# A change to a kernel

A Trainium2 kernel in Tile for eight cores. Each change is traced through the code before it is run; then its result is given, and at the end why.

## The inputs

From the reference program:

~~~python
kernel_name = 'mk_adj_preln_d2_adj_512_3f3451'
def setup_float32(seed: int = 0):
    np.random.seed(seed)
    _w = jnp.asarray
    def _rec_inputs():
        import jax
        import jax.numpy as jnp
        _gk = jax.random.key(0)
        x = -0.0002928 + 1 * jax.random.normal(jax.random.fold_in(_gk, 1), (32, 512, 512), jnp.float32)
        _a = jax.random.bernoulli(jax.random.fold_in(_gk, 2), 0.0078125, (512, 512))
        _af = _a.astype(jnp.float32)
        adj = _af
        return x, adj
    x, adj = _rec_inputs()
    def _L0_gnn_setup():
        import jax, jax.numpy as jnp
        import numpy as np
        B, N, D, H = (4, 2048, 512, 8)
        HD = D // H
        key = jax.random.key(0)
        ks = jax.random.split(key, 10)
        x = jax.random.normal(ks[0], (B, N, D), dtype=jnp.float32)
        adj = (jax.random.uniform(ks[1], (N, N)) < 0.1).astype(jnp.float32)
        s = 1.0 / np.sqrt(D)
        Wq = jax.random.normal(ks[2], (D, D), dtype=jnp.float32) * s
        Wk = jax.random.normal(ks[3], (D, D), dtype=jnp.float32) * s
        Wv = jax.random.normal(ks[4], (D, D), dtype=jnp.float32) * s
        Wo = jax.random.normal(ks[5], (D, D), dtype=jnp.float32) * s
        bq = jnp.zeros((D,), jnp.float32)
        bk = jnp.zeros((D,), jnp.float32)
        bv = jnp.zeros((D,), jnp.float32)
        bo = jnp.zeros((D,), jnp.float32)
        return {'x': x, 'adj': adj, 'Wq': Wq, 'bq': bq, 'Wk': Wk, 'bk': bk, 'Wv': Wv, 'bv': bv, 'Wo': Wo, 'bo': bo}
    _L0_gnn_all = _L0_gnn_setup()
    _L0_gnn_in = {k: v for k, v in _L0_gnn_all.items() if k in ('Wq', 'bq', 'Wk', 'bk', 'Wv', 'bv', 'Wo', 'bo', )}
    del _L0_gnn_all
    def _L1_gnn_setup():
        import jax, jax.numpy as jnp
        import numpy as np
        ALPHA = 0.2
        key = jax.random.key(0)
        k0, k1, k2, k3 = jax.random.split(key, 4)
        B, N, C, F = (64, 1024, 512, 512)
        x = jax.random.normal(k0, (B, N, C), dtype=jnp.float32)
        W = jax.random.normal(k1, (C, F), dtype=jnp.float32) * (1.414 / np.sqrt(C + F))
        a = jax.random.normal(k2, (2 * F, 1), dtype=jnp.float32) * (1.414 / np.sqrt(2 * F + 1))
        beta = jnp.ones((1,), dtype=jnp.float32)
        mask = (jax.random.uniform(k3, (N, N)) < 0.3).astype(jnp.float32)
        return {'x': x, 'W': W, 'a': a, 'beta': beta, 'mask': mask}
    _L1_gnn_all = _L1_gnn_setup()
    _L1_gnn_in = {k: v for k, v in _L1_gnn_all.items() if k in ('W', 'a', 'beta', )}
    del _L1_gnn_all
    return {
        "x": x,
        "adj": adj,
        "L0_gnn_Wq": _L0_gnn_in["Wq"],
        "L0_gnn_bq": _L0_gnn_in["bq"],
        "L0_gnn_Wk": _L0_gnn_in["Wk"],
        "L0_gnn_bk": _L0_gnn_in["bk"],
        "L0_gnn_Wv": _L0_gnn_in["Wv"],
        "L0_gnn_bv": _L0_gnn_in["bv"],
        "L0_gnn_Wo": _L0_gnn_in["Wo"],
        "L0_gnn_bo": _L0_gnn_in["bo"],
        "L1_gnn_W": _L1_gnn_in["W"],
        "L1_gnn_a": _L1_gnn_in["a"],
        "L1_gnn_beta": _L1_gnn_in["beta"],
    }
def setup_inputs():
    return {k: jnp.asarray(v).astype(jnp.bfloat16) for k, v in setup_float32(0).items()}
~~~

## The kernel

This version passes the check below.

~~~python
from contextlib import ExitStack
import concourse.bass as bass
import concourse.tile as tile
from concourse import mybir
from concourse.replica_groups import get_cc_xor_peer_info
F32 = mybir.dt.float32
BF = mybir.dt.bfloat16
ACT = mybir.ActivationFunctionType
ALU = mybir.AluOpType
PSUM = bass.MemoryType.PSUM
B, N, D, H, HD = 4, 512, 512, 8, 64
R_MIN, R_MAX = 1.0e-30, 1.0e30
MM, TR = 1.05, 0.27
POOL_HEADS = ((0, 1), (2, 1))
T = 4
def input_shard_spec():
    return {"x": (("core_a", "core_b", "hbm"), None, None)}
def kernel(tc, ins, outs):
    nc = tc.nc
    out = outs[0]
    x_d = ins["x"]
    with (
        tc.tile_pool(name="const", bufs=1) as cst,
        tc.tile_pool(name="work", bufs=2) as wk,
        tc.tile_pool(name="small", bufs=4) as sm,
        tc.tile_pool(name="gath", bufs=1, space=bass.MemoryType.DRAM) as gp,
        tc.tile_pool(name="ps", bufs=2, space=PSUM) as ps,
    ):
        def mm_ps(shape=(128, 512), dt=F32, name="mm"):
            return ps.tile(list(shape), dt, tag="mm", bufs=4, name=name)
        nc.scalar.preload_act_table_set("natural_log_exp_and_others")
        xs = []
        for b in range(B):
            xt = cst.tile([128, T, D], BF, name=f"x{b}")
            xs.append(xt)
        for t in range(0, T, 2):
            nc.sync.dma_start(out=xs[0][:, t : t + 2, :], in_=x_d[0].rearrange("(t p) d -> p t d", t=T)[:, t : t + 2, :])
        def wload(key, eng):
            w = cst.tile([128, T, D], BF, name="w_" + key)
            eng.dma_start(out=w[:], in_=ins[key].rearrange("(t p) d -> p t d", p=128))
            return w
        wv = wload("L0_gnn_Wv", nc.scalar)
        adjT = cst.tile([128, T, N], BF, name="adjT")
        nc.sync.dma_start_transpose(out=adjT[:], in_=ins["adj"][:, :])
        wq = wload("L0_gnn_Wq", nc.sync)
        wk_ = wload("L0_gnn_Wk", nc.sync)
        cols = cst.tile([128, 3, T], BF, name="cols")
        for i, key in enumerate(("L0_gnn_bq", "L0_gnn_bk", "L0_gnn_bv")):
            nc.sync.dma_start(out=cols[:, i, :], in_=ins[key].rearrange("(t p) -> p t", p=128))
        nc.sync.dma_start(out=xs[1][:], in_=x_d[1].rearrange("(t p) d -> p t d", t=T))
        wo = wload("L0_gnn_Wo", nc.sync)
        w1 = wload("L1_gnn_W", nc.sync)
        nc.sync.dma_start(out=xs[2][:], in_=x_d[2].rearrange("(t p) d -> p t d", t=T))
        nc.sync.dma_start(out=xs[3][:], in_=x_d[3].rearrange("(t p) d -> p t d", t=T))
        w1T = wk.tile([128, T, D], BF, tag="E2", bufs=1, name="w1T")
        nc.sync.dma_start_transpose(out=w1T[:], in_=ins["L1_gnn_W"][:, :])
        bo_b = cst.tile([128, D], BF, name="bo_b")
        nc.sync.dma_start(out=bo_b[:], in_=ins["L0_gnn_bo"][:].unsqueeze(0).to_broadcast([128, D]))
        acol = cst.tile([128, 2, T], BF, name="acol")
        nc.sync.dma_start(out=acol[:], in_=ins["L1_gnn_a"].rearrange("(k t p) one -> p k (t one)", k=2, p=128))
        beta_b = cst.tile([128, 1], BF, name="beta_b")
        nc.sync.dma_start(out=beta_b[:], in_=ins["L1_gnn_beta"][:].unsqueeze(0).to_broadcast([128, 1]))
        ident = cst.tile([128, 128], BF, name="ident")
        nc.gpsimd.memset(ident[:], 1.0)
        nc.gpsimd.affine_select(
            out=ident[:], in_=ident[:], pattern=[[-1, 128]], compare_op=ALU.is_equal, fill=0.0, base=0, channel_multiplier=1
        )
        ones = cst.tile([128, 128], BF, name="ones")
        nc.vector.memset(ones[:], 1.0)
        eps = cst.tile([128, 1], F32, name="eps")
        nc.vector.memset(eps[:], 1e-5)
        colsf = cst.tile([128, 3, T], F32, name="colsf")
        betaf = cst.tile([128, 1], F32, name="betaf")
        Rall = cst.tile([128, B, H + 1, T], F32, name="Rall")
        maskT = cst.tile([128, T, N], BF, name="maskT")
        ne8 = cst.tile([128, N], BF, name="ne8")
        emp = cst.tile([128, N], BF, name="emp")
        def prep_adj():
            nc.vector.tensor_copy(colsf[:], cols[:])
            nc.vector.tensor_copy(betaf[:], beta_b[:])
            dg = mm_ps()
            for tk in range(T):
                nc.tensor.matmul(dg[:], ones[:], adjT[:, tk, :], start=tk == 0, stop=tk == T - 1)
            nc.vector.tensor_scalar(ne8[:], dg[:], 0.5, 0.125, ALU.is_ge, ALU.mult)
            nc.vector.tensor_scalar(emp[:], dg[:], 0.5, None, ALU.is_lt)
            for tk in range(T):
                nc.vector.tensor_tensor(maskT[:, tk, :], adjT[:, tk, :], emp[:], ALU.max)
        bo2 = cst.tile([128, D], F32, name="bo2")
        wa = cst.tile([128, T, 2], BF, name="wa")
        wa1b = cst.tile([128, T, 128], BF, name="wa1b")
        def prep_late():
            bvb = cst.tile([128, T, 128], BF, name="bvb")
            for t in range(T):
                nc.vector.tensor_copy(bvb[:, t, :], cols[:, 2, t : t + 1].to_broadcast([128, 128]))
            p = mm_ps()
            for t in range(T):
                nc.tensor.matmul(p[:], bvb[:, t, :], wo[:, t, :], start=t == 0, stop=t == T - 1)
            nc.vector.tensor_tensor(bo2[:], p[:], bo_b[:], ALU.add)
            yield MM
            p = mm_ps((128, T, 2))
            for ct in range(T):
                for ft in range(T):
                    nc.tensor.matmul(
                        p[:, ct, :], w1T[:, ft, ct * 128 : (ct + 1) * 128], acol[:, :, ft], start=ft == 0, stop=ft == T - 1
                    )
            nc.vector.tensor_copy(wa[:], p[:])
            for t in range(T):
                nc.vector.tensor_copy(wa1b[:, t, :], wa[:, t, 0:1].to_broadcast([128, 128]))
            yield
        ov = out.rearrange("(r b) (t p) d -> b p r t d", b=B, t=T)
        nsend = [0]
        held = ExitStack()
        cc = None
        def send(b, t0, w, y):
            sem = cc.sems[nsend[0]]
            nsend[0] += 1
            last = b == B - 1
            for arm in tc.SwitchCoreId([mybir.EngineType.Pool, mybir.EngineType.SP]):
                lr = arm.logical
                r = lr % 8
                base = lr - r
                nd = arm.node_id_4
                if last:
                    region = G3[:, t0 // w]
                else:
                    region = G[b][t0 // w]
                if r:
                    pi = get_cc_xor_peer_info(lr, r, node_id_4=nd)
                    dst = region[:, r - 1, :] if last else region[r - 1]
                    cc.remote_dma(
                        dst,
                        y[:, t0 : t0 + w, :].rearrange("p t d -> p (t d)"),
                        remote_sem=sem,
                        pid=pi.peer_pid,
                        routing_id=pi.peer_routing_id,
                        dma_engine_mask=pi.peer_dma_mask,
                    )
                else:
                    cc.wait_entry_barrier(synchronizes=[region])
                    tot = sum(
                        get_cc_xor_peer_info(base + k, k, node_id_4=nd).peer_dma_mask.bit_count() for k in range(1, 8)
                    )
                    nc.sync.dma_start(out=ov[b, :, 0, t0 : t0 + w, :], in_=y[:, t0 : t0 + w, :])
                    cc.wait_inc(sem, tot, acquire=[region])
                    if last:
                        nc.sync.dma_start(
                            out=ov[b, :, 1:8, t0 : t0 + w, :], in_=region.rearrange("p r (t d) -> p r t d", t=w)
                        )
                    else:
                        for t in range(w):
                            nc.sync.dma_start(
                                out=ov[b, :, 1:8, t0 + t, :].rearrange("p r d -> r p d"),
                                in_=region[:, :, t * D : (t + 1) * D],
                            )
        def ln_parts(n=T):
            st = sm.tile([128, T, 6], F32, tag="st", name="st")
            mv = sm.tile([128, T, 2], F32, tag="mv", name="mv")
            ve = sm.tile([128, T], F32, tag="ve", name="ve")
            rs = sm.tile([128, T], F32, tag="rs", name="rs")
            def stats(src, t):
                nc.vector.bn_stats(st[:, t, :], src[:, t, :])
                nc.vector.bn_aggr(mv[:, t, :], st[:, t, :])
            def rstd(sl):
                nc.scalar.activation(ve[:, sl], mv[:, sl, 1], ACT.Ln, bias=eps[:])
                nc.scalar.activation(rs[:, sl], ve[:, sl], ACT.Exp, scale=-0.5)
                return rs, mv
            def norm(src, dst, t):
                nc.vector.tensor_scalar(
                    dst[:, t, :], src[:, t, :], mv[:, t, 0:1], rs[:, t : t + 1], ALU.subtract, ALU.mult
                )
            return stats, rstd, norm
        def layernorm(src, dst):
            stats, rstd, norm = ln_parts()
            for t in range(T):
                stats(src, t)
            rstd(slice(0, T))
            for t in range(T):
                norm(src, dst, t)
        def layernorm_fine(src, dst, dstT):
            stats, rstd, norm = ln_parts()
            for t in range(T):
                stats(src, t)
                rstd(slice(t, t + 1))
                norm(src, dst, t)
                if dstT is not None:
                    transpose_token(dst, dstT[:, t], t, True)
        def transpose_block(src, dst, dt, relu):
            p = mm_ps((128, T, 128), BF)
            for t in range(T):
                nc.tensor.transpose(p[:, t, :], src[:, t, dt * 128 : (dt + 1) * 128], ident[:])
            f = ACT.Relu if relu else ACT.Copy
            nc.scalar.activation(dst[:, dt, :], p[:].rearrange("p a b -> p (a b)"), f)
        def transpose_token(src, dst, t, relu):
            p = mm_ps((128, T, 128), BF)
            for dt in range(T):
                nc.tensor.transpose(p[:, dt, :], src[:, t, dt * 128 : (dt + 1) * 128], ident[:])
            f = ACT.Relu if relu else ACT.Copy
            nc.scalar.activation(dst, p[:], f)
        def project(out_ps, lhs, rhs):
            for dt in range(T):
                nc.tensor.matmul(out_ps, lhs(dt), rhs(dt), start=dt == 0, stop=dt == T - 1)
        hTs = [cst.tile([128, T, T, 128], BF, name=f"hT{b}") for b in range(B)]
        def layernorm_relu(src, dst):
            stats, rstd, norm = ln_parts()
            for t in range(T):
                stats(src, t)
            rs, mv = rstd(slice(0, T))
            nm = sm.tile([128, T], F32, tag="nm", name="nm")
            nc.vector.scalar_tensor_tensor(nm[:], mv[:, :, 0], -1.0, rs[:], ALU.mult, ALU.mult)
            for t in range(T):
                nc.scalar.activation(dst[:, t, :], src[:, t, :], ACT.Relu, bias=nm[:, t : t + 1], scale=rs[:, t : t + 1])
        def transpose_dma(dst, src):
            nc.sync.dma_start_transpose(
                out=dst[:].rearrange("p a b c -> p (a b) c"), in_=src[:].rearrange("p t d -> p (t d)")
            )
        def early_hT(b):
            hn = wk.tile([128, T, D], BF, tag="hn", bufs=2, name="hn")
            layernorm_relu(xs[b], hn)
            transpose_dma(hTs[b], hn)
        st_a = {}
        st_o = {}
        def stage_a(b):
            hT = hTs[b]
            if b == 0:
                hn = wk.tile([128, T, D], BF, tag="hn", bufs=2, name="hn")
                layernorm_fine(xs[b], hn, hT)
                yield 4 * TR
            else:
                yield 0
                for dt in range(T):
                    yield 0
            QT = wk.tile([128, T, N], BF, tag="QT", name="QT")
            KT = wk.tile([128, T, N], BF, tag="KT", name="KT")
            V = wk.tile([128, T, H, HD + 1], BF, tag="V", name="V")
            st_a[b] = (QT, KT, V)
            nc.gpsimd.memset(V[:, :, :, HD : HD + 1], 1.0)
            def q_unit(m):
                sl = slice(m * 128, (m + 1) * 128)
                p = mm_ps()
                project(p[:], lambda dt: wq[:, dt, sl], lambda dt: hT[:, :, dt, :])
                nc.vector.scalar_tensor_tensor(QT[:, m, :], p[:], colsf[:, 0, m : m + 1], ne8[:], ALU.add, ALU.mult)
            def k_unit(m):
                sl = slice(m * 128, (m + 1) * 128)
                p = mm_ps()
                project(p[:], lambda dt: wk_[:, dt, sl], lambda dt: hT[:, :, dt, :])
                nc.scalar.activation(KT[:, m, :], p[:], ACT.Identity, bias=colsf[:, 1, m : m + 1])
            def v_unit(t):
                sl = slice(t * 128, (t + 1) * 128)
                p = mm_ps()
                project(p[:], lambda dt: hT[:, t, dt, :], lambda dt: wv[:, dt, :])
                nc.scalar.activation(V[:, t, :, 0:HD], p[:].rearrange("p (h d) -> p h d", h=H), ACT.Copy)
            if b == 0:
                for t in range(T):
                    v_unit(t)
                yield 4 * MM
                prep_adj()
                for m in range(2):
                    q_unit(m)
                    k_unit(m)
                yield 4 * MM
            else:
                q_unit(0)
                yield MM
                k_unit(0)
                yield MM
                for t in range(T):
                    v_unit(t)
                    yield MM
                q_unit(1)
                yield MM
                k_unit(1)
                yield MM
            for m in (2, 3):
                q_unit(m)
                yield MM
                k_unit(m)
                yield MM
        def stage_b(b):
            QT, KT, V = st_a[b]
            O = wk.tile([128, T, D], BF, tag="O", name="O")
            st_o[b] = O
            P = {}
            def score(i):
                m, kt = divmod(i, T)
                if kt == 0:
                    P[m] = wk.tile([128, 2, T, N], BF, tag="P", bufs=3, name="P")
                s = ps.tile([128, 2, N], F32, tag="s", bufs=2, name="s")
                for a in range(2):
                    sl = slice(a * 64, a * 64 + 64)
                    nc.tensor.matmul(
                        s[:, a, :], KT[sl, m, kt * 128 : (kt + 1) * 128], QT[sl, m, :], start=True, stop=True
                    )
                nc.scalar.activation(P[m][:, :, kt, :], s[:], ACT.Exp)
                if kt == T - 1:
                    for a in range(2):
                        eng = nc.gpsimd if (m, a) in POOL_HEADS else nc.vector
                        mi = eng.tensor_tensor(P[m][:, a], P[m][:, a], maskT[:], ALU.mult)
                        if (m, a) == POOL_HEADS[-1]:
                            with tc.issue_after(mi.ins):
                                for t in range(T):
                                    nc.gpsimd.tensor_tensor(xs[b][:, t, :], xs[b][:, t, :], bo2[:], ALU.add)
            def av(h):
                m, a = divmod(h, 2)
                o = mm_ps((128, T, HD + 1))
                for qt in range(T):
                    for kt in range(T):
                        nc.tensor.matmul(
                            o[:, qt, :],
                            P[m][:, a, kt, qt * 128 : (qt + 1) * 128],
                            V[:, kt, h, :],
                            start=kt == 0,
                            stop=kt == T - 1,
                        )
                nc.vector.reciprocal(Rall[:, b, h, :], o[:, :, HD])
                nc.vector.tensor_tensor(
                    O[:, :, h * HD : (h + 1) * HD],
                    o[:, :, 0:HD],
                    Rall[:, b, h, :].unsqueeze(2).to_broadcast([128, T, HD]),
                    ALU.mult,
                )
            return score, av
        def stage_c(b):
            last = b == B - 1
            by_dma = b < 3
            O = st_o[b]
            OT = wk.tile([128, T, T, 128], BF, tag="OT", bufs=1, name="OT")
            if by_dma:
                transpose_dma(OT, O)
                yield 0
            else:
                for t in range(T):
                    transpose_token(O, OT[:, t], t, False)
                    yield TR
            x2 = xs[b]
            for t in range(T):
                p = mm_ps()
                project(p[:], lambda dt: OT[:, t, dt, :], lambda dt: wo[:, dt, :])
                nc.vector.tensor_tensor(x2[:, t, :], p[:], x2[:, t, :], ALU.add)
                yield MM
            hx = wk.tile([128, T, D], BF, tag="hn", bufs=2, name="hx")
            hxT = wk.tile([128, T, T, 128], BF, tag="hxT", bufs=1, name="hxT")
            if b < 2:
                layernorm_relu(x2, hx)
                transpose_dma(hxT, hx)
                yield 0
            else:
                if last:
                    layernorm_fine(x2, hx, None)
                else:
                    layernorm(x2, hx)
                yield 0
                for t in range(T):
                    transpose_token(hx, hxT[:, t], t, True)
                    yield TR
            s2p = mm_ps((128, T, 2))
            for t in range(T):
                project(s2p[:, t, :], lambda dt: hxT[:, t, dt, :], lambda dt: wa[:, dt, :])
            s2 = sm.tile([128, T, 2], F32, tag="s2", name="s2")
            nc.vector.tensor_copy(s2[:], s2p[:])
            s1p = mm_ps()
            project(s1p[:], lambda dt: wa1b[:, dt, :], lambda dt: hxT[:, :, dt, :])
            E = wk.tile([128, T, N], BF, tag="E", name="E")
            E2 = wk.tile([128, T, N], BF, tag="E2", bufs=1, name="E2")
            for t in range(T):
                nc.vector.scalar_tensor_tensor(E[:, t, :], s1p[:], s2[:, t, 1:2], adjT[:, t, :], ALU.add, ALU.mult)
                if last:
                    nc.vector.tensor_scalar(E2[:, t, :], E[:, t, :], 0.2, None, ALU.mult)
                    nc.vector.tensor_tensor(E[:, t, :], E[:, t, :], E2[:, t, :], ALU.max)
                    nc.scalar.activation(E[:, t, :], E[:, t, :], ACT.Exp)
            if not last:
                nc.vector.tensor_scalar(E2[:], E[:], 0.2, None, ALU.mult)
                nc.vector.tensor_tensor(E[:], E[:], E2[:], ALU.max)
                nc.scalar.activation(E[:], E[:], ACT.Exp)
            yield MM
            hh = wk.tile([128, T, D], BF, tag="hh", bufs=1, name="hh")
            bh = wk.tile([128, T, D], BF, tag="bh", bufs=1, name="bh")
            for t in range(T):
                p = mm_ps()
                project(p[:], lambda dt: hxT[:, t, dt, :], lambda dt: w1[:, dt, :])
                nc.scalar.activation(hh[:, t, :], p[:], ACT.Copy)
                nc.gpsimd.tensor_scalar(bh[:, t, :], hh[:, t, :], betaf[:], 0.0, ALU.mult, ALU.add)
                yield MM
            rp = mm_ps((128, T, 1))
            for it in range(T):
                project(rp[:, it, :], lambda jt: E[:, jt, it * 128 : (it + 1) * 128], lambda jt: ones[:, 0:1])
            nc.vector.reciprocal(Rall[:, b, H, :], rp[:, :, 0])
            y = wk.tile([128, T, D], BF, tag="y", name="y")
            st_y[b] = y
            ex = wk.tile([128, T, D], BF, tag="ex", bufs=1, name="ex")
            for it in range(T):
                p = mm_ps()
                project(p[:], lambda jt: E[:, jt, it * 128 : (it + 1) * 128], lambda jt: hh[:, jt, :])
                nc.vector.scalar_tensor_tensor(
                    y[:, it, :], p[:], Rall[:, b, H, it : it + 1], bh[:, it, :], ALU.mult, ALU.add
                )
                nc.scalar.activation(ex[:, it, :], y[:, it, :], ACT.Exp)
                nc.vector.tensor_scalar(ex[:, it, :], ex[:, it, :], 1.0, -1.0, ALU.min, ALU.add)
                nc.vector.tensor_tensor(y[:, it, :], y[:, it, :], ex[:, it, :], ALU.max)
                (nc.vector if last else nc.gpsimd).tensor_tensor(y[:, it, :], y[:, it, :], x2[:, it, :], ALU.add)
                if b >= B - 2:
                    if last and it == 0:
                        check_sums()
                        inc = cc.remote_dma_broadcast_einops(
                            every[:], mine[:], remote_sem=cc.sems[-1], repeat="R p f -> S p R f"
                        )
                        cc.wait_inc(cc.sems[-1], inc, acquire=[every[:]])
                    send(b, it, 1, y)
                yield MM
        st_y = {}
        def pull(gen, n):
            for _ in range(n):
                w = next(gen, None)
                if w is None:
                    return
                yield w
        def chain(*parts):
            for g, n in parts:
                yield from pull(g, n)
        ALL = 99
        acnt = cst.tile([128, 1], F32, name="acnt")
        def check_adj():
            one = wk.tile([128, T, N], BF, tag="E", name="isone")
            nc.vector.tensor_scalar(one[:], adjT[:], 1.0, None, ALU.is_equal)
            junk = wk.tile([128, T, N], BF, tag="E", name="junk")
            nc.vector.scalar_tensor_tensor(
                junk[:], adjT[:], 0.0, one[:], ALU.is_equal, ALU.add, accum_out=acnt[:]
            )
            yield 0
        def check_sums():
            n = B * (H + 1) * T
            R = Rall[:].rearrange("p b h t -> p (b h t)")
            lo = sm.tile([128, n], F32, tag="lo", bufs=1, name="lo")
            both = sm.tile([128, n], F32, tag="both", bufs=1, name="both")
            cnt = sm.tile([128, 1], F32, tag="cnt", bufs=1, name="cnt")
            nc.vector.tensor_scalar(lo[:], R, R_MIN, None, ALU.is_ge)
            nc.vector.scalar_tensor_tensor(both[:], R, R_MAX, lo[:], ALU.is_le, ALU.mult, accum_out=cnt[:])
            nc.vector.tensor_tensor(cnt[:], cnt[:], acnt[:], ALU.add)
            nc.vector.tensor_scalar(mine[:], cnt[:].to_broadcast([128, 4]), n + T * N - 0.5, None, ALU.is_lt)
        def exact_batch(b, adjn, negm, wa2b):
            x2 = xs[b]
            nc.sync.dma_start(out=x2[:], in_=x_d[b].rearrange("(t p) d -> p t d", t=T))
            hn = wk.tile([128, T, D], BF, tag="hn", bufs=2, name="hn")
            layernorm(x2, hn)
            hT = wk.tile([128, T, N], BF, tag="hxT", bufs=1, name="hTe")
            for dt in range(T):
                transpose_block(hn, hT, dt, True)
            QT = wk.tile([128, T, N], BF, tag="QT", name="QTe")
            KT = wk.tile([128, T, N], BF, tag="KT", name="KTe")
            V = wk.tile([128, T, D], BF, tag="V", name="Ve")
            for m in range(T):
                sl = slice(m * 128, (m + 1) * 128)
                for w, c, dst in ((wq, 0, QT), (wk_, 1, KT)):
                    p = mm_ps()
                    project(p[:], lambda dt: w[:, dt, sl], lambda dt: hT[:, dt, :])
                    nc.scalar.activation(dst[:, m, :], p[:], ACT.Identity, bias=colsf[:, c, m : m + 1])
                p = mm_ps()
                project(p[:], lambda dt: hT[:, dt, sl], lambda dt: wv[:, dt, :])
                nc.scalar.activation(V[:, m, :], p[:], ACT.Copy)
            for t in range(T):
                nc.vector.tensor_tensor(x2[:, t, :], x2[:, t, :], bo2[:], ALU.add)
            def softmax_T(sf, dstT):
                mx = sm.tile([128, 1], F32, tag="mx", name="mx")
                zs = sm.tile([128, 1], F32, tag="zs", name="zs")
                nc.vector.reduce_max(mx[:], sf[:], axis=mybir.AxisListType.X)
                nc.vector.tensor_scalar(mx[:], mx[:], -1.0, None, ALU.mult)
                pe = wk.tile([128, N], BF, tag="ex", bufs=1, name="pe")
                nc.scalar.activation(pe[:], sf[:], ACT.Exp, bias=mx[:], accum_out=zs[:])
                nc.vector.reciprocal(zs[:], zs[:])
                p = mm_ps((128, T, 128), BF)
                for kt in range(T):
                    nc.tensor.transpose(p[:, kt, :], pe[:, kt * 128 : (kt + 1) * 128], ident[:])
                nc.vector.tensor_copy(dstT, p[:])
                return zs
            O = wk.tile([128, T, D], BF, tag="O", name="Oe")
            for h in range(H):
                m, a = divmod(h, 2)
                sl = slice(a * 64, a * 64 + 64)
                hd = slice(h * HD, (h + 1) * HD)
                for qt in range(T):
                    p = mm_ps()
                    nc.tensor.matmul(
                        p[:], QT[sl, m, qt * 128 : (qt + 1) * 128], KT[sl, m, :], start=True, stop=True
                    )
                    sf = wk.tile([128, N], F32, tag="bh", bufs=1, name="sf")
                    nc.vector.scalar_tensor_tensor(sf[:], p[:], 0.125, negm[:, qt, :], ALU.mult, ALU.add)
                    PT = wk.tile([128, T, 128], BF, tag="E2", bufs=1, name="PT")
                    r = softmax_T(sf, PT[:])
                    o = mm_ps((128, HD))
                    project(o[:], lambda kt: PT[:, kt, :], lambda kt: V[:, kt, hd])
                    nc.vector.tensor_scalar(O[:, qt, hd], o[:], r[:], None, ALU.mult)
            OT = wk.tile([128, T, N], BF, tag="OT", bufs=1, name="OTe")
            for dt in range(T):
                transpose_block(O, OT, dt, False)
            for t in range(T):
                p = mm_ps()
                project(p[:], lambda dt: OT[:, dt, t * 128 : (t + 1) * 128], lambda dt: wo[:, dt, :])
                nc.vector.tensor_tensor(x2[:, t, :], p[:], x2[:, t, :], ALU.add)
            hx = wk.tile([128, T, D], BF, tag="hn", bufs=2, name="hxe")
            layernorm(x2, hx)
            hxT = wk.tile([128, T, N], BF, tag="hxT", bufs=1, name="hxTe")
            for dt in range(T):
                transpose_block(hx, hxT, dt, True)
            s1p = mm_ps((128, T, 2))
            for t in range(T):
                project(s1p[:, t, :], lambda dt: hxT[:, dt, t * 128 : (t + 1) * 128], lambda dt: wa[:, dt, :])
            s1 = sm.tile([128, T, 2], F32, tag="s2", name="s1e")
            nc.vector.tensor_copy(s1[:], s1p[:])
            s2p = mm_ps()
            project(s2p[:], lambda dt: wa2b[:, dt, :], lambda dt: hxT[:, dt, :])
            hh = wk.tile([128, T, D], BF, tag="hh", bufs=1, name="hhe")
            for t in range(T):
                p = mm_ps()
                project(p[:], lambda dt: hxT[:, dt, t * 128 : (t + 1) * 128], lambda dt: w1[:, dt, :])
                nc.scalar.activation(hh[:, t, :], p[:], ACT.Copy)
            for it in range(T):
                sf = wk.tile([128, N], F32, tag="bh", bufs=1, name="ef")
                nc.vector.tensor_scalar(sf[:], s2p[:], s1[:, it, 0:1], None, ALU.add)
                nc.vector.scalar_tensor_tensor(sf[:], sf[:], 0.2, sf[:], ALU.mult, ALU.max)
                nc.vector.tensor_tensor(sf[:], sf[:], adjn[:, it, :], ALU.mult)
                AT = wk.tile([128, T, 128], BF, tag="E2", bufs=1, name="AT")
                r = softmax_T(sf, AT[:])
                p = mm_ps()
                project(p[:], lambda jt: AT[:, jt, :], lambda jt: hh[:, jt, :])
                z = wk.tile([128, D], F32, tag="bh", bufs=1, name="ze")
                nc.vector.tensor_scalar(z[:], hh[:, it, :], betaf[:], None, ALU.mult)
                nc.vector.scalar_tensor_tensor(z[:], p[:], r[:], z[:], ALU.mult, ALU.add)
                e = wk.tile([128, D], F32, tag="ex", bufs=1, name="ee")
                nc.vector.tensor_scalar(e[:], z[:], 0.0, None, ALU.min)
                nc.scalar.activation(e[:], e[:], ACT.Exp)
                nc.vector.tensor_scalar(e[:], e[:], -1.0, None, ALU.add)
                nc.vector.tensor_tensor(z[:], z[:], e[:], ALU.max)
                nc.vector.tensor_tensor(x2[:, it, :], z[:], x2[:, it, :], ALU.add)
        def exact_all():
            adjn = wk.tile([128, T, N], BF, tag="E", name="adjn")
            nc.sync.dma_start(out=adjn[:], in_=ins["adj"].rearrange("(t p) k -> p t k", t=T))
            negm = wk.tile([128, T, N], F32, tag="P", bufs=3, name="negm")
            nc.vector.tensor_scalar(negm[:], adjn[:], -1.0, 1.0e9, ALU.add, ALU.mult)
            wa2b = wk.tile([128, T, 128], BF, tag="E", name="wa2b")
            for t in range(T):
                nc.vector.tensor_copy(wa2b[:, t, :], wa[:, t, 1:2].to_broadcast([128, 128]))
            for b in range(B):
                exact_batch(b, adjn, negm, wa2b)
        def send_exact(flag, sem):
            for arm in tc.SwitchCoreId([mybir.EngineType.Pool, mybir.EngineType.SP]):
                lr = arm.logical
                r = lr % 8
                nd = arm.node_id_4
                with tc.If(flag > 0):
                    if r:
                        pi = get_cc_xor_peer_info(lr, r, node_id_4=nd)
                        for b in range(B):
                            cc.remote_dma(
                                GX[b][r - 1],
                                xs[b][:].rearrange("p t d -> p (t d)"),
                                remote_sem=sem,
                                pid=pi.peer_pid,
                                routing_id=pi.peer_routing_id,
                                dma_engine_mask=pi.peer_dma_mask,
                            )
                    else:
                        cc.wait_entry_barrier(synchronizes=[g[:] for g in GX])
                        tot = sum(
                            get_cc_xor_peer_info(lr - r + k, k, node_id_4=nd).peer_dma_mask.bit_count()
                            for k in range(1, 8)
                        )
                        for b in range(B):
                            nc.sync.dma_start(out=ov[b, :, 0], in_=xs[b][:])
                        cc.wait_inc(sem, B * tot, acquire=[g[:] for g in GX])
                        for b in range(B):
                            for k in range(7):
                                nc.sync.dma_start(
                                    out=ov[b, :, k + 1], in_=GX[b][k].rearrange("p (t d) -> p t d", t=T)
                                )
        GX = [gp.tile([7, 128, T * D], BF, name=f"GX{b}") for b in range(B)]
        mine = cst.tile([128, 4], F32, name="mine")
        every = cst.tile([128, 8, 4], F32, name="every")
        G = [[gp.tile([7, 128, w * D], BF, name=f"G{b}_{c}") for c in range(T // w)] for b, w in enumerate((2, 2, 1))]
        G3 = cst.tile([128, T, 7, D], BF, name="G3")
        gA = {b: stage_a(b) for b in range(B)}
        gC = {}
        def C(b, n):
            if b not in gC:
                gC[b] = stage_c(b)
            yield from pull(gC[b], n)
        def A(b, n):
            yield from pull(gA[b], n)
        def early(b):
            early_hT(b)
            yield 0
        def open_sends():
            nonlocal cc
            cc = held.enter_context(
                tc.collective(
                    replica_groups=[list(range(8))],
                    shared_outs=[G3[:], every[:]] + [g[:] for gb in G for g in gb] + [g[:] for g in GX],
                    sems=2 * (B - 2) + 2 * T + 2,
                )
            )
            yield 0
        def sends(b):
            for c2 in range(2):
                send(b, 2 * c2, 2, st_y[b])
            yield 0
        late = prep_late()
        plans = [
            ((A(0, 4), A(1, 8), pull(late, 1), early(2), A(1, 5), pull(late, ALL), check_adj()), 14 * MM),
            ((A(1, 4), A(2, 5), C(0, 1), A(2, 3), early(3), C(0, 4), A(2, 2), C(0, 1), A(2, 3)), 16 * MM),
            ((A(2, 4), A(3, 5), C(0, 1), C(1, 1), C(0, 4), C(1, 4), A(3, 2), C(1, 1), C(0, 4), A(3, 6)), 25 * MM),
            (
                (A(3, 4), C(1, 1), C(2, 1), C(1, 4), open_sends(), C(2, 5), C(1, 4), sends(0), C(2, 5), sends(1), C(2, 2)),
                20 * MM + 4 * TR,
            ),
        ]
        spill = [None]
        def period(b):
            score, av = stage_b(b)
            parts, total = plans[b]
            fill = (w for part in parts for w in part)
            done = 0.0
            for j in range(8):
                score(2 * j)
                score(2 * j + 1)
                if j % 2:
                    while done < total * (2 * j + 1) / 16:
                        w = next(fill, None)
                        if w is None:
                            break
                        done += w
                    prev, pair = (av, j // 2 - 1) if j > 1 else (spill[0], 3)
                    if prev:
                        prev(2 * pair)
                        prev(2 * pair + 1)
                while done < total * (2 * j + 2) / 16:
                    w = next(fill, None)
                    if w is None:
                        break
                    done += w
            for _ in fill:
                pass
            spill[0] = av
        for _ in A(0, 3):
            pass
        early_hT(1)
        for b in range(B - 1):
            period(b)
        period(B - 1)
        for h in (6, 7):
            spill[0](h)
        for part in (C(3, 4), C(2, 2), C(3, 5), C(2, ALL), C(3, ALL)):
            for _ in part:
                pass
        worst = sm.tile([128, 4], F32, tag="worst", bufs=1, name="worst")
        nc.vector.reduce_max(worst[:], every[:].rearrange("p r f -> p f r"), axis=mybir.AxisListType.X)
        worst_b = sm.tile([128, 4], BF, tag="worst_b", bufs=1, name="worst_b")
        nc.vector.tensor_copy(worst_b[:], worst[:])
        worst_p = mm_ps((128, 4))
        nc.tensor.matmul(worst_p[:], ones[:], worst_b[:], start=True, stop=True)
        worst_i = sm.tile([128, 4], mybir.dt.int32, tag="worst_i", bufs=1, name="worst_i")
        nc.vector.tensor_copy(worst_i[:], worst_p[:])
        flag = nc.values_load(worst_i[0:1, 0:1], min_val=0, max_val=128)
        with tc.If(flag > 0):
            exact_all()
        send_exact(flag, cc.sems[-2])
        held.close()
~~~

## The check

Each version is built for the chip and then run in the instruction-level simulator with its race detector on. The run must end, and the outputs must be finite and agree with the reference within bounds. A version can fail by a data race, a semaphore race, a deadlock, NaN or inf, wrong values, a read of memory that it has not written, or a refusal by the build. The simulator fills memory that was never written with NaN and refuses most reads of bytes that still belong to an earlier tile. Tile gives a tile its slot at its first write; tiles of one tag take their slots in the order in which the code first writes them, while other ready work may be reordered; a deadlock over slots is found when the kernel is built.

## Change 1, to the kernel above

~~~diff
--- before.py
+++ after.py
@@ -607,8 +607,8 @@
             ((A(1, 4), A(2, 5), C(0, 1), A(2, 3), early(3), C(0, 4), A(2, 2), C(0, 1), A(2, 3)), 16 * MM),
             ((A(2, 4), A(3, 5), C(0, 1), C(1, 1), C(0, 4), C(1, 4), A(3, 2), C(1, 1), C(0, 4), A(3, 6)), 25 * MM),
             (
-                (A(3, 4), C(1, 1), C(2, 1), C(1, 4), open_sends(), C(2, 5), C(1, 4), sends(0), C(2, 5), sends(1), C(2, 2)),
-                20 * MM + 4 * TR,
+                (A(3, 4), C(2, 1), C(1, 1), open_sends(), C(2, 5), sends(0), C(1, 4), C(2, 4), C(1, 4), C(2, 1), sends(1), C(2, 4)),
+                22 * MM + 4 * TR,
             ),
         ]
         spill = [None]
~~~

### Trace

1. The diff has one hunk, in `plans[3]`.
   - Parts order: `C(2, 1)` moves ahead of `C(1, 1)`. `open_sends()` and `C(2, 5)` move ahead of `C(1, 4)`, and `sends(0)` follows `C(2, 5)`. The later `C(2, 5)` becomes `C(2, 4)` and `C(2, 1)`, and the tail `C(2, 2)` becomes `C(2, 4)`. Tags touched include OT, O, hn, hxT, E, E2, hh, bh, y.
   - Total: `20 * MM + 4 * TR` becomes `22 * MM + 4 * TR`. This moves the thresholds in `period(3)`.

2. Yield counts. `stage_c(1)` yields 1 (OT), 4 (x2), 1 (hx), 1 (E), 4 (hh), 4 (y), which is 15. Plan 2 takes 6, and new plan 3 takes 1+4+4 = 9, so all 15 are drawn. `stage_c(2)` yields 1+4+1+4+1+4+4 = 19. The old plan took 13; the new one takes 1+5+4+1+4 = 15, ending after hh. The tail's `C(2, 2)` now computes y for it = 0 and 1 with their sends, and `C(2, ALL)` does the rest. The sends of batch 2 still precede those of batch 3, so the `nsend` order holds.

3. Does a bufs=1 tag cross between batches 1 and 2? hxT(2) is first written by the four transposes in `C(2, 4)`. The last reads of hxT(1) are in the hh units of the first `C(1, 4)`, which comes earlier. hh(2) and bh(2) are written in the final `C(2, 4)`, after the second `C(1, 4)` has read hh(1) and bh(1). E2(1) is done within its own unit. No cycle over slots here.

4. y has two slots. y(0) is read by `sends(0)`, y(1) by `sends(1)`, and y(2) is first written in the tail. `open_sends()` still precedes `sends(0)`, so `cc` is set, and `st_y[1]` is set by the second `C(1, 4)` before `sends(1)`. That place closes.

5. OT(2) is filled by `transpose_dma(OT, O)` in the first step of `stage_c(2)`, which reads all of `O = st_o[2]`. Who writes O(2)? `av(h)` writes `O[:, :, h * HD : (h + 1) * HD]`. In `period(2)`, j=3, 5, 7 call pairs 0, 1, 2, so only heads 0 to 5. Heads 6 and 7, columns 384 to 511, come from `spill[0]` at j=1 of `period(3)`. Is `C(2, 1)` still drawn after that call?

6. The old thresholds: total = 21 + 1.08 = 22.08. At j=0 the fill runs until 2.76, which takes three units of `A(3, 4)`, done = 3.15. `stage_a(3)` has 17 yields and plan 2 took 13, so `A(3, 4)` is q2, k2, q3, k3 at 1.05 each. At j=1 the first loop runs until 22.08·3/16 = 4.14, and the fourth unit brings done to 4.20. The loop stops, `prev(6)` and `prev(7)` run, and `C(2, 1)` is drawn only later.

7. The new thresholds: total = 23.1 + 1.08 = 24.18. At j=0 the limit is 3.0225, so three units, done = 3.15. At j=1 the limit is 24.18·3/16 = 4.534. The fourth unit gives 4.20, still below it. The next draw enters `C(2, 1)`: it creates `stage_c(2)` and emits `transpose_dma(OT, O)`, weight 0. The next draw, `C(1, 1)`, brings done to 5.25 and the loop stops. Only then come `prev(6)` and `prev(7)`.

8. So the transpose of O(2) is emitted before the writes of its columns 384 to 511. Could dependency tracking restore the order? It follows the order in the code: a later write is ordered behind the earlier read, not the reverse. O has two slots, so O(2) sits where O(0) was; those columns still hold O(0)'s bytes when the DMA reads them. Nothing else writes them under O(2)'s name.

9. The later middle units of `period(3)` bring no second fault of this kind: `score` for m = 2 starts at j=4, after `A(3, 4)`, and the x2(2) projections come after OT(2).

10. Forecast: the reordering of slots holds, but the larger total together with `C(2, 1)` placed first makes the read of a quarter of O(2) precede its writes on every schedule. It should be met as a refused read of bytes belonging to an earlier tile, before any wrong output could be compared.

Verdict before the run: it reads memory that it has not written, or goes out of bounds (chance of passing: 3 in 100).

### Result

The version read memory that it had not written, or went out of bounds.

~~~text
concourse.bass_interp.WorkerFailure: Worker process crashed during simulation: 1 (exit code 1), 2 (exit code 1), 3 (exit code 1), 4 (exit code 1), 5 (exit code 1), 6 (exit code 1), 7 (exit code 1), 8 (exit code 1)
Worker 1 raised RuntimeError: Attempt to read data for sbuf tensor O_1024 (id: 94) accessed memory that's potentially conflicting with
- O_314 (line 280, id: 55)
(The other workers' errors are in this exception's `raised`, and on stderr.)
~~~

## Trying a fix

Steps 7 and 8 found this. `O_1024` is likely O(2), and `O_314` likely O(0), whose bytes columns 384 to 511 still hold. A repair can give step 7's extra draw, past 4.20, to `C(1, 1)`, which needs no head of O(2).

~~~diff
--- before.py
+++ after.py
@@ -608,5 +608,5 @@
             ((A(2, 4), A(3, 5), C(0, 1), C(1, 1), C(0, 4), C(1, 4), A(3, 2), C(1, 1), C(0, 4), A(3, 6)), 25 * MM),
             (
-                (A(3, 4), C(2, 1), C(1, 1), open_sends(), C(2, 5), sends(0), C(1, 4), C(2, 4), C(1, 4), C(2, 1), sends(1), C(2, 4)),
+                (A(3, 4), C(1, 1), C(2, 1), open_sends(), C(2, 5), sends(0), C(1, 4), C(2, 4), C(1, 4), C(2, 1), sends(1), C(2, 4)),
                 22 * MM + 4 * TR,
             ),
~~~

At j=1 `C(1, 1)` takes done from 4.20 to 5.25, past 4.534, so `prev(6)` and `prev(7)` fill O(2) before the transpose is emitted. The count stays 15 yields for batch 2, and hxT, hh, bh and y keep the order of steps 3 and 4. What remains is a fault the crash hid: sends now stand between other units, and y(2) and its sends move wholly into the tail. That risk looks modest. Chance of passing: 87 in 100.

The patched version passed the check.

The run confirms that moving `C(1, 1)` ahead of `C(2, 1)` cures the fault; no other hidden fault showed, and the patched version was not run on a chip. It gives up the change's first swap and keeps the rest, with `22 * MM + 4 * TR`. "move wholly into the tail" is false: the first kernel's 13 draws already left all of y(2) there. `plans[2]` needs no mending: `C(0, 1)` passes its 4.92 before `C(1, 1)` comes.

## Why change 1 failed

Tile orders a read behind only those writes of its bytes that the code has already emitted, so the writer must come first in the code. The thresholds of `period` give that order. Before the change the limit 4.14 stopped the loop at 4.20, and `C(1, 1)` stood before `C(2, 1)` as a second guard. On a chip, by the code's order, batch 2's projection would take old bytes for two heads (not run).

The trace in hindsight. The forecast of the trace was right, by the real cause. Steps 5 and 7 decided it, and both hold: step 5 named the missing writer, and step 7 recounted the threshold. The yield counts of 15 and 19, and the draws of 9, 13 and 15, recount correctly.

The result confirms step 8's refused read; that the older tile is batch 0's stays likely, since the message names no batch. The failing run came after the build, which bears out step 3 on slots and step 4 on `cc` and `st_y[1]` being set in time. The patched version kept the new total and all the other moves of the change and passed, which bears out steps 2 to 4 and 9 for that order and shows that moving `C(2, 1)` back behind `C(1, 1)` was enough; by step 6's count the old total would also have kept the transpose behind the two heads.

To carry over. When a change reorders weighted fill parts or alters their total, recompute each threshold against the running sum, and check that no unit, whatever its weight, is now emitted ahead of the deferred writer of the tile it reads.
